# A change to a kernel

A Trainium2 kernel in Tile for eight cores. Each change is traced through the code before it is run; then its result is given, and at the end why.

## The reference

~~~python
import numpy as np
import jax
import jax.numpy as jnp
def _softmax(x, axis=-1):
    return jax.nn.softmax(x, axis=axis)
def _gelu(x):
    return jax.nn.gelu(x, approximate=True)
def _silu(x):
    return jax.nn.silu(x)
def _sigmoid(x):
    return jax.nn.sigmoid(x)
def _layernorm(x, axis=-1, eps=1e-05):
    m = jnp.mean(x, axis=axis, keepdims=True)
    v = jnp.var(x, axis=axis, keepdims=True)
    return (x - m) / jnp.sqrt(v + eps)
def _scatter_add(tgt, idx, src, axis=0):
    return tgt.at[idx].add(src)
def _segment_sum(src, seg, n):
    return jax.ops.segment_sum(src, seg, n)
kernel_name = 'mk_xattn_seq_d1_seqx_r8_24beea'
def setup_float32(seed: int=0):
    np.random.seed(seed)
    _w = jnp.asarray
    def _rec_inputs():
        import jax
        import jax.numpy as jnp
        _rk = jax.random.key(0)
        x = -0.000719 + 1.001 * jax.random.normal(jax.random.fold_in(_rk, 1), (4, 256, 160), jnp.float32)
        _lenS = 256 - jax.random.randint(jax.random.fold_in(_rk, 7), (4,), 0, max(1, 256 // 4) + 1, jnp.int32)
        _lenS2 = 1601 - jax.random.randint(jax.random.fold_in(_rk, 8), (4,), 0, max(1, 1601 // 4) + 1, jnp.int32)
        _ctx_2048P = jax.random.normal(jax.random.fold_in(_rk, 11), (4, 16, 256), jnp.float32)
        _ctx_2048c = jax.random.dirichlet(jax.random.fold_in(_rk, 511), 0.3 * jnp.ones((16,), jnp.float32), (4, 1601))
        _ctx_2048t = jnp.einsum('bsk,bkd->bsd', _ctx_2048c, _ctx_2048P)
        _ctx_2048t = _ctx_2048t * jax.lax.rsqrt(jnp.mean(jnp.square(_ctx_2048t)) + 1e-12) * 0.953939
        ctx_2048 = 0.00257118 + 0.99863 * (_ctx_2048t + 0.3 * jax.random.normal(jax.random.fold_in(_rk, 611), (4, 1601, 256), jnp.float32))
        fside_S_0 = jax.random.uniform(jax.random.fold_in(_rk, 12), (256,), jnp.float32, 0.0, 0.999706)
        return (x, ctx_2048, fside_S_0)
    x, ctx_2048, fside_S_0 = _rec_inputs()
    def _L0_xattn_setup():
        import jax, jax.numpy as jnp
        import numpy as np
        HEADS = 20
        NUM_TOKENS = 4
        IP_SCALE = 1.0
        SEM_SCALE = 0.5
        RESCALE = 1.0
        EPS = 1e-12
        def _l2norm(x, axis=-1):
            n = jnp.sqrt(jnp.sum(x * x, axis=axis, keepdims=True))
            return x / jnp.maximum(n, EPS)
        key = jax.random.key(0)
        ks = jax.random.split(key, 10)
        B, S, C = (2, 128, 160)
        T, E = (81, 256)
        inp = {'hidden_states': jax.random.normal(ks[0], (B, S, C), jnp.float32), 'encoder_hidden_states': jax.random.normal(ks[1], (B, T, E), jnp.float32), 'spatial_mask': jax.random.uniform(ks[2], (S,), jnp.float32), 'W_q': jax.random.normal(ks[3], (C, C), jnp.float32) * C ** (-0.5), 'W_k': jax.random.normal(ks[4], (E, C), jnp.float32) * E ** (-0.5), 'W_v': jax.random.normal(ks[5], (E, C), jnp.float32) * E ** (-0.5), 'W_k_ip': jax.random.normal(ks[6], (E, C), jnp.float32) * E ** (-0.5), 'W_v_ip': jax.random.normal(ks[7], (E, C), jnp.float32) * E ** (-0.5), 'W_out': jax.random.normal(ks[8], (C, C), jnp.float32) * C ** (-0.5), 'b_out': jnp.zeros((C,), jnp.float32)}
        return inp
    _L0_xattn_all = _L0_xattn_setup()
    _L0_xattn_in = {k: v for k, v in _L0_xattn_all.items() if k in ('W_q', 'W_k', 'W_v', 'W_k_ip', 'W_v_ip', 'W_out', 'b_out')}
    del _L0_xattn_all
    return {'x': x, 'ctx_2048': ctx_2048, 'fside_S_0': fside_S_0, 'L0_xattn_W_q': _L0_xattn_in['W_q'], 'L0_xattn_W_k': _L0_xattn_in['W_k'], 'L0_xattn_W_v': _L0_xattn_in['W_v'], 'L0_xattn_W_k_ip': _L0_xattn_in['W_k_ip'], 'L0_xattn_W_v_ip': _L0_xattn_in['W_v_ip'], 'L0_xattn_W_out': _L0_xattn_in['W_out'], 'L0_xattn_b_out': _L0_xattn_in['b_out']}
def reference_float32(x, ctx_2048, fside_S_0, L0_xattn_W_q, L0_xattn_W_k, L0_xattn_W_v, L0_xattn_W_k_ip, L0_xattn_W_v_ip, L0_xattn_W_out, L0_xattn_b_out):
    import jax
    import jax.numpy as jnp
    def _L0_xattn_ref(hidden_states, encoder_hidden_states, spatial_mask, W_q, W_k, W_v, W_k_ip, W_v_ip, W_out, b_out):
        import jax, jax.numpy as jnp
        import numpy as np
        HEADS = 20
        NUM_TOKENS = 4
        IP_SCALE = 1.0
        SEM_SCALE = 0.5
        RESCALE = 1.0
        EPS = 1e-12
        def _l2norm(x, axis=-1):
            n = jnp.sqrt(jnp.sum(x * x, axis=axis, keepdims=True))
            return x / jnp.maximum(n, EPS)
        B, S, C = hidden_states.shape
        H = HEADS
        Dh = C // H
        attn_scale = Dh ** (-0.5)
        residual = hidden_states
        text_ehs = encoder_hidden_states[:, :-NUM_TOKENS]
        ip_ehs = encoder_hidden_states[:, -NUM_TOKENS:]
        def heads(x):
            return x.reshape(B, -1, H, Dh).transpose(0, 2, 1, 3)
        q = heads(hidden_states @ W_q)
        k_t = heads(text_ehs @ W_k)
        v_t = heads(text_ehs @ W_v)
        scores_t = jnp.einsum('bhsd,bhtd->bhst', q, k_t) * attn_scale
        probs_t = jax.nn.softmax(scores_t, axis=-1)
        text_out = jnp.einsum('bhst,bhtd->bhsd', probs_t, v_t)
        text_out = text_out.transpose(0, 2, 1, 3).reshape(B, S, C)
        k_ip = heads(ip_ehs @ W_k_ip)
        v_ip = heads(ip_ehs @ W_v_ip)
        attn_scores = jnp.einsum('bhsd,bhnd->bhsn', q, k_ip) * attn_scale
        qsem = jnp.einsum('bhst,bte->bhse', probs_t, text_ehs)
        qsem = _l2norm(qsem)
        ip_n = _l2norm(ip_ehs)
        sem = jnp.einsum('bhse,bne->bhsn', qsem, ip_n)
        sem = jax.lax.stop_gradient(sem)
        fused = attn_scores + SEM_SCALE * sem
        probs_ip = jax.nn.softmax(fused, axis=-1)
        probs_ip = probs_ip * spatial_mask[None, None, :, None]
        ip_out = jnp.einsum('bhsn,bhnd->bhsd', probs_ip, v_ip)
        ip_out = ip_out.transpose(0, 2, 1, 3).reshape(B, S, C)
        out = text_out + IP_SCALE * ip_out
        out = out @ W_out + b_out
        out = out + residual
        return out / RESCALE
    x = _L0_xattn_ref(x, ctx_2048, fside_S_0, L0_xattn_W_q, L0_xattn_W_k, L0_xattn_W_v, L0_xattn_W_k_ip, L0_xattn_W_v_ip, L0_xattn_W_out, L0_xattn_b_out)
    return x
_drawn_inputs = setup_float32
def setup_float32(seed=0):
    import zlib
    import numpy as np
    out = dict(_drawn_inputs(seed))
    spreads = {'L0_xattn_b_out': (0.0, 0.1)}
    factors = {}
    for name, (base, spread) in spreads.items():
        noise = np.random.default_rng([zlib.crc32(name.encode()), seed]).standard_normal(out[name].shape)
        drawn = base * np.exp(spread * noise) if base else spread * noise
        out[name] = jnp.asarray(drawn.astype(out[name].dtype))
    for name, factor in factors.items():
        out[name] = (out[name] * factor).astype(out[name].dtype)
    return out
def setup_inputs():
    return {k: jnp.asarray(v).astype(jnp.bfloat16) for k, v in setup_float32(0).items()}
def reference(**inputs):
    out = reference_float32(**{k: v.astype(jnp.float32) for k, v in inputs.items()})
    return jax.tree.map(lambda v: v.astype(jnp.bfloat16), out)
~~~

## The kernel

This version passes the check below.

~~~python
import numpy as np
import concourse.bass as bass
import concourse.tile as tile
from concourse import mybir
from concourse.libnrt import PhysicalAddress, get_dma_mask_from_physical, logical_to_physical_core_id
BF = mybir.dt.bfloat16
F32 = mybir.dt.float32
AF = mybir.ActivationFunctionType
OP = mybir.AluOpType
AX = mybir.AxisListType
NG, NJ = 5, 3
NQ = 3
W = 280
UW = 269
SCALE = 8.0 ** -0.5
LN_SCALE = float(2.0 ** 20)
PRE = "ffff a f aa a f a f 22 f a f a 2 a aa 3 aa 3 22 a 2 a 2 3 a 33 3 2 3"
POST = ("3 2 3 2 3 2", "3 3")
LIMIT = 70.0
def input_shard_spec():
    b = ("core_a", "core_b")
    return {"x": (b, None, None), "ctx_2048": (b, None, None),
            "L0_xattn_W_q": (None, "hbm"), "L0_xattn_W_k": (None, "hbm"), "L0_xattn_W_v": (None, "hbm"),
            "L0_xattn_W_k_ip": (None, "hbm"), "L0_xattn_W_v_ip": (None, "hbm"), "L0_xattn_W_out": ("hbm", None)}
def kernel(tc, ins, outs):
    nc = tc.nc
    out = outs[0]
    x, ctx, fs = ins["x"], ins["ctx_2048"], ins["fside_S_0"]
    wq, wk, wv = ins["L0_xattn_W_q"], ins["L0_xattn_W_k"], ins["L0_xattn_W_v"]
    wki, wvi = ins["L0_xattn_W_k_ip"], ins["L0_xattn_W_v_ip"]
    wo, bo = ins["L0_xattn_W_out"], ins["L0_xattn_b_out"]
    from contextlib import ExitStack
    with ExitStack() as es:
        sb = es.enter_context(tc.tile_pool(name="sb", bufs=1))
        wk_pool = es.enter_context(tc.tile_pool(name="wkp", bufs=2))
        ps = es.enter_context(tc.tile_pool(name="ps", bufs=1, space=bass.MemoryType.PSUM))
        vcopy, acopy, pcopy = nc.vector.tensor_copy, nc.scalar.copy, nc.gpsimd.tensor_copy
        def bank(shape, dt=F32, name="bk", tag="ub"):
            return ps.tile(shape, dt, name=name, tag=tag, bufs=2)
        EC = [sb.tile([128, 12, W], BF, name=f"EC{c}") for c in range(2)]
        main = ctx[0, 0:1536, :].rearrange("(p c) e -> p c e", c=12)
        eye = sb.tile([128, 128], BF, name="eye")
        m16 = sb.tile([128, 4, 4], F32, name="m16")
        maskt = sb.tile([128, 4], F32, name="maskt")
        MK = sb.tile([128, 4, 128], BF, name="MK")
        xt = sb.tile([128, 2, 160], BF, name="xt")
        WQ = sb.tile([80, 176], BF, name="WQ")
        WK = sb.tile([128, 176], BF, name="WK")
        WVI = sb.tile([128, 2, 84], BF, name="WVI")
        WKI = sb.tile([128, 176], BF, name="WKI")
        WVP = sb.tile([128, 2, 80], BF, name="WVP")
        WOT = sb.tile([80, 160], BF, name="WOT")
        WW = sb.tile([121, 160], BF, name="WW")
        m80 = sb.tile([80, 10], F32, name="m80")
        eyeh = sb.tile([128, 128], BF, name="eyeh")
        fsb = sb.tile([128, 2], BF, name="fsb")
        tl = sb.tile([65, 256], BF, name="tl")
        ET5 = sb.tile([128, 5, W], BF, name="ET5")
        warm = sb.tile([128, 512], BF, name="warm")
        ones = sb.tile([128, 128], BF, name="ones")
        ET_ = mybir.EngineType
        order = es.enter_context(ExitStack())
        order.enter_context(tc.manual_schedule(engines={ET_.PE, ET_.Activation, ET_.DVE, ET_.Pool}))
        nc.scalar.preload_act_table_set("natural_log_exp_and_others")
        nc.vector.memset(warm[:], 0.0)
        nc.vector.memset(eye[:], 1.0)
        nc.vector.memset(m16[:], 1.0)
        nc.gpsimd.affine_select(eye[:], eye[:], [[-1, 128]], OP.is_equal, 0.0, base=0, channel_multiplier=1)
        nc.gpsimd.affine_select(m16[:], m16[:], [[-8, 4], [-32, 4]], OP.is_ge, 0.0, base=0, channel_multiplier=1)
        nc.gpsimd.affine_select(m16[:], m16[:], [[8, 4], [32, 4]], OP.is_ge, 0.0, base=7, channel_multiplier=-1)
        nc.vector.tensor_reduce(maskt[:], m16[:], AX.X, OP.add)
        vcopy(MK[:], maskt[:].unsqueeze(2).to_broadcast([128, 4, 128]))
        nc.sync.dma_start(out=xt[:], in_=x[0, :, :].rearrange("(i b k) c -> k i b c", b=2, k=2))
        nc.scalar.dma_start(out=EC[0][:, 0:4, 8:264], in_=main[:, 0:4, :])
        nc.gpsimd.dma_start(out=tl[:], in_=ctx[0, 1536:1601, :])
        nc.scalar.dma_start(out=WK[:, 0:160], in_=wk[:, :].rearrange("(p a) c -> p (a c)", a=2))
        nc.sync.dma_start(out=WQ[:, 0:160], in_=wq[:, :].rearrange("(p a) c -> p (a c)", a=2))
        nc.sync.dma_start(out=EC[0][:, 4:8, 8:264], in_=main[:, 4:8, :])
        nc.scalar.dma_start(out=WVI[:, :, 0:80], in_=wv[:, :].rearrange("(p a) c -> p a c", a=2))
        nc.sync.dma_start(out=EC[0][:, 8:12, 8:264], in_=main[:, 8:12, :])
        for j in range(2):
            nc.sync.dma_start(out=ET5[64 * j:64 * j + 64, :, 8:264],
                              in_=ctx[0, 1536:1600, :].unsqueeze(1).to_broadcast([64, 5, 256]))
        nc.sync.dma_start(out=EC[1][:, :, 8:264], in_=main[:, :, :])
        for k in range(2):
            nc.sync.dma_start(out=fsb[64 * k:64 * k + 64], in_=fs[:].rearrange("(i b k) -> k i b", b=2, k=2)[k])
        nc.sync.dma_start(out=WW[120:121, :], in_=bo[:].rearrange("(a c) -> a c", a=1))
        nc.sync.dma_start(out=WKI[:, 0:160], in_=wki[:, :].rearrange("(p a) c -> p (a c)", a=2))
        nc.sync.dma_start(out=WVP[:], in_=wvi[:, :].rearrange("(p a) c -> p a c", a=2))
        nc.sync.dma_start(out=WOT[:], in_=wo[:, :])
        nc.sync.dma_start(out=WW[40:120, :], in_=wo[:, :])
        nc.vector.memset(WQ[:, 160:176], 0.0)
        nc.vector.memset(WK[:, 160:176], 0.0)
        nc.gpsimd.memset(WKI[:, 160:176], 0.0)
        for c in range(2):
            nc.gpsimd.memset(EC[c][:, :, 264:265], 1.0)
        nc.gpsimd.memset(ET5[:, :, 264:265], 1.0)
        nc.gpsimd.memset(ones[:], 4.0)
        nc.gpsimd.memset(m80[:], 1.0)
        nc.gpsimd.affine_select(m80[:], m80[:], [[-8, 10]], OP.is_ge, 0.0, base=0, channel_multiplier=1)
        nc.gpsimd.affine_select(m80[:], m80[:], [[8, 10]], OP.is_ge, 0.0, base=7, channel_multiplier=-1)
        nc.gpsimd.tensor_scalar(eyeh[:], eye[:], 0.5, None, OP.mult)
        lnb = sb.tile([128, 2], F32, name="lnb")
        nc.gpsimd.memset(lnb[:, 0:1], 1e-30)
        nc.gpsimd.memset(lnb[:, 1:2], float(0.5 * np.log(LN_SCALE)))
        def rsqrt(ap):
            nc.scalar.activation(ap, ap, AF.Ln, scale=LN_SCALE, bias=lnb[:, 0:1])
            nc.scalar.activation(ap, ap, AF.Exp, scale=-0.5, bias=lnb[:, 1:2])
        wps = bank([128, 512], F32, "wps", "ua")
        def warmup(k, n):
            for _ in range(k):
                nc.tensor.matmul(wps[:, 0:n], warm[:, 0:128], warm[:, 0:n], start=True, stop=True)
        xT = sb.tile([80, 2, 256], BF, name="xT")
        QR = sb.tile([128, NQ, 256], BF, name="QR")
        QB = [sb.tile([128, 4, 128], BF, name=f"QB_{g}") for g in range(NG)]
        ETs = [sb.tile([128, 2, 4, 128], BF, name=f"ET_{s}") for s in range(NJ)]
        KG = sb.tile([128, NQ, NJ, 128], BF, name="KG")
        VT = sb.tile([128, 12, 84], BF, name="VT")
        def qquads(lo, hi, q_ps, copy=vcopy):
            for q in range(lo, hi):
                for a in range(2):
                    for r in range(4):
                        nc.tensor.matmul(q_ps[32 * r:32 * r + 32, q - lo, :], WQ[:, 80 * a + 32 * q:80 * a + 32 * q + 32],
                                         xT[:, a, :], start=(a == 0), stop=(a == 1), tile_position=(0, 32 * r),
                                         skip_group_check=True)
            return lambda: copy(QR[:, lo:hi, :], q_ps)
        def qmask(g):
            q, m = g // 2, 2 * (g % 2)
            for j in range(2):
                nc.vector.tensor_scalar(QB[g][:].rearrange("p (b j) s -> p b j s", b=2)[:, :, j],
                                        QR[:, q, :].rearrange("p (b s) -> p b s", b=2), maskt[:, m + j:m + j + 1], None, OP.mult)
        def transposes(s, tps, engs, halves=(0, 1)):
            for eh in halves:
                for c in range(4):
                    nc.tensor.transpose(tps[eh][:, c, :], EC[0][:, 4 * s + c, 8:264].rearrange("p (e a) -> p a e", a=2)[:, eh, :], eye[:])
            for eh in halves:
                if engs[eh]:
                    engs[eh](ETs[s][:, eh], tps[eh])
        def kproj(s, q0, q1, copy, tag):
            kp = bank([128, q1 - q0, 128], F32, "kp", tag)
            for q in range(q0, q1):
                for eh in range(2):
                    for r in range(4):
                        nc.tensor.matmul(kp[32 * r:32 * r + 32, q - q0, :], WK[:, 80 * eh + 32 * q:80 * eh + 32 * q + 32],
                                         ETs[s][:, eh, r, :], start=(eh == 0), stop=(eh == 1),
                                         tile_position=(0, 32 * r), skip_group_check=True)
            return lambda: copy(KG[:, q0:q1, s, :], kp[:])
        def slots(e, c0, c1):
            ap = EC[e][:, c0:c1, :]
            return bass.AP(tensor=ap.tensor, offset=ap.offset, ap=[ap.ap[0], [W, c1 - c0], [UW, 2], [1, 8]])
        def vproj(c0, tag):
            vp = bank([128, 2, 84], F32, "vp", tag)
            for i in range(2):
                c = c0 + i
                for eh in range(2):
                    nc.tensor.matmul(vp[:, i, :], ETs[c // 4][:, eh, c % 4, :], WVI[:, eh, :],
                                     start=(eh == 0), stop=(eh == 1))
            def evac():
                vcopy(VT[:, c0:c0 + 2, :], vp[:])
                fill_v(0, c0, c0 + 2)
                fill_ip(0, c0, c0 + 2)
            return evac
        def fill_v(g, c0=0, c1=12):
            pcopy(slots(g % 2, c0, c1), VT[:, c0:c1, 16 * g:16 * g + 16].rearrange("p c (k d) -> p c k d", k=2))
        def fill_ip(c, c0=0, c1=12):
            pcopy(EC[c][:, c0:c1, 265:269], VT[:, c0:c1, 80:84])
        PT, PTT, UB = {}, {}, {}
        def scores(g, s):
            sc = ps.tile([128, 4, 512], F32, name="sc", tag="sc", bufs=1)
            for r in range(4):
                nc.tensor.matmul(sc[:, r, :], KG[32 * r:32 * r + 32, g // 2, s, :],
                                 QB[g][32 * r:32 * r + 32].rearrange("p h s -> p (h s)"),
                                 start=True, stop=True, tile_position=(32 * r, 0))
            pt = wk_pool.tile([128, 4, 4, 128], BF, name="pt", tag="pt", bufs=7)
            nc.scalar.activation(pt[:].rearrange("p r h s -> p r (h s)"), sc[:], AF.Exp, scale=SCALE)
            PT[g, s] = pt
        def ubank(g, j):
            if (g, j) in UB:
                return UB[g, j], False
            UB[g, j] = bank([128, 512], F32, f"ub{j}", "ua" if j < 2 else "ub")
            return UB[g, j], True
        def umain(g, s, heads, stop=False):
            for j in heads:
                ub, first = ubank(g, j)
                e = EC[g % 2]
                o = 0 if j % 2 == 0 else 8
                for c in range(4):
                    nc.tensor.matmul(ub[:, 0:UW], PT[g, s][:, c, j, :], e[:, 4 * s + c, o:o + UW],
                                     start=(first and c == 0), stop=(stop and c == 3))
        def utail(g, heads, stops=()):
            first = {u: ubank(g, u)[1] for u in heads}
            for u in heads:
                j, bk = u % 2, u // 2
                nc.tensor.matmul(UB[g, u][:, 0:UW], PTT["t"][64 * j:64 * j + 61, g, 128 * bk:128 * bk + 128],
                                 ET5[64 * j:64 * j + 61, g, 8 * j:8 * j + UW],
                                 start=first[u], stop=u in stops, tile_position=(64 * j, 0))
        warmup(5, 512)
        xT_ps = bank([80, 2, 2, 128], BF, "xT_ps", "ua")
        for a in range(2):
            for bk in range(2):
                nc.tensor.transpose(xT_ps[:, a, bk, :], xt[:, bk, :].rearrange("p (c a) -> p a c", a=2)[:, a, :], eye[:])
        acopy(xT[:].rearrange("p a (b s) -> p a b s", b=2), xT_ps[:])
        tp0 = [bank([128, 4, 128], BF, "tp0")[:] for _ in range(2)]
        transposes(0, tp0, (vcopy, vcopy))
        qquads(0, 1, bank([128, 1, 256], F32, "q0", "ua")[:], acopy)()
        kproj(0, 0, 1, acopy, "ub")()
        qmask(0)
        tt = bank([128, 2, 66], BF, "tt", "ua")
        for eh in range(2):
            nc.tensor.transpose(tt[:, eh, 0:65], tl[:].rearrange("p (e a) -> p a e", a=2)[:, eh, :], eye[0:65, 0:65])
        ETT = sb.tile([128, 2, 65], BF, name="ETT")
        acopy(ETT[:], tt[:, :, 0:65])
        acopy(WVI[:, :, 80:84], ETT[:, :, 61:65])
        tp1 = bank([128, 2, 4, 128], BF, "tp1")
        transposes(1, [tp1[:, 0], tp1[:, 1]], (vcopy, vcopy))
        qquads(1, 2, bank([128, 1, 256], F32, "q1", "ua")[:], acopy)()
        scores(0, 0)
        ev = vproj(0, "ua"), vproj(2, "ua")
        ev[0]()
        kproj(1, 0, 1, vcopy, "ub")()
        ev[1]()
        tp2 = bank([128, 2, 4, 128], BF, "tp2")
        transposes(2, [tp2[:, 0], tp2[:, 1]], (vcopy, vcopy))
        qquads(2, 3, bank([128, 1, 256], F32, "q2")[:], acopy)()
        vproj(4, "ua")()
        vproj(6, "ua")()
        scores(0, 1)
        kproj(2, 0, 1, vcopy, "ub")()
        vproj(8, "ub")()
        qmask(1)
        umain(0, 0, (0, 1))
        def tails():
            sc = ps.tile([128, 4, 512], F32, name="sc", tag="sc", bufs=1)
            for g in range(NG):
                r, m = g % 4, 2 * (g % 2)
                nc.tensor.matmul(sc[:, r, 256 * (g // 4):256 * (g // 4) + 256],
                                 KTB[32 * r:32 * r + 32, g // 2, m:m + 2].rearrange("p j t -> p (j t)"),
                                 QR[32 * r:32 * r + 32, g // 2, :],
                                 start=True, stop=True, tile_position=(32 * r, 0))
            ptt = sb.tile([128, NG, 256], BF, name="ptt")
            nc.scalar.activation(ptt[:, 0:4], sc[:, :, 0:256], AF.Exp, scale=SCALE)
            nc.scalar.activation(ptt[:, 4], sc[:, 0, 256:512], AF.Exp, scale=SCALE)
            PTT["t"] = ptt
        KTS = sb.tile([128, NQ, 64], BF, name="KTS")
        KTB = sb.tile([128, NQ, 4, 64], BF, name="KTB")
        VTT = sb.tile([128, 80], BF, name="VTT")
        kt_ps = bank([128, NQ, 64], F32, "kt_ps")
        for q in range(NQ):
            for eh in range(2):
                for r in range(4):
                    nc.tensor.matmul(kt_ps[32 * r:32 * r + 32, q, :], WK[:, 80 * eh + 32 * q:80 * eh + 32 * q + 32],
                                     ETT[:, eh, 0:64], start=(eh == 0), stop=(eh == 1),
                                     tile_position=(0, 32 * r), skip_group_check=True)
        vcopy(KTS[:], kt_ps[:])
        nc.vector.tensor_tensor(KTB[:], KTS[:].unsqueeze(2).to_broadcast([128, NQ, 4, 64]),
                                MK[:, :, 0:64].unsqueeze(1).to_broadcast([128, NQ, 4, 64]), OP.mult)
        vproj(10, "ub")()
        scores(0, 2)
        umain(0, 1, (0, 1))
        fill_ip(1)
        fill_v(1)
        vt_ps = bank([128, 84], F32, "vt_ps")
        for eh in range(2):
            for k in range(2):
                nc.tensor.matmul(vt_ps[64 * k:64 * k + 64, :], ETT[:, eh, 0:64], WVI[:, eh, :],
                                 start=(eh == 0), stop=(eh == 1), tile_position=(0, 64 * k), skip_group_check=True)
        vcopy(VTT[:], vt_ps[:, 0:80])
        vcopy(ET5[:, :, 265:269], vt_ps[:, 80:84].unsqueeze(1).to_broadcast([128, 5, 4]))
        for j in range(2):
            pcopy(ET5[:, :, 269 * j:269 * j + 8], VTT[:].rearrange("p (g q) -> p g q", g=5)[:, :, 8 * j:8 * j + 8])
        kproj(0, 1, 3, vcopy, "ub")()
        kproj(1, 1, 3, vcopy, "ub")()
        tails()
        umain(0, 2, (0, 1))
        kproj(2, 1, 3, vcopy, "ub")()
        KB = sb.tile([32, NQ, 4, 4], BF, name="KB")
        VB = sb.tile([80, 10, 4], BF, name="VB")
        SIP = sb.tile([128, 2, 12, 4], F32, name="SIP")
        ETB = sb.tile([128, 128], BF, name="ETB")
        half = sb.tile([128, 2], F32, name="half")
        Y = sb.tile([128, 2, 121], BF, name="Y")
        ipn = sb.tile([128, 4], F32, name="ipn")
        ipm = sb.tile([128, 4], F32, name="ipm")
        SIN = sb.tile([128, 2, 2, 4], F32, name="SIN")
        sq = sb.tile([128, 2, 4], BF, name="sq")
        nc.gpsimd.memset(Y[:, :, 120:121], 0.5)
        nc.gpsimd.tensor_tensor(sq[:], ETT[:, :, 61:65], ETT[:, :, 61:65], OP.mult)
        fsf = sb.tile([128, 2], F32, name="fsf")
        ipb = []
        def ip_setup1():
            b = bank([128, 512], F32, "ips")
            ipb.append(b)
            ki = b[0:32, 0:12].rearrange("p (u n) -> p u n", n=4)
            for q in range(NQ):
                for eh in range(2):
                    nc.tensor.matmul(ki[:, q, :], WKI[:, 80 * eh + 32 * q:80 * eh + 32 * q + 32], ETT[:, eh, 61:65],
                                     start=(eh == 0), stop=(eh == 1), skip_group_check=True)
            for eh in range(2):
                nc.tensor.matmul(b[0:80, 16:20], WVP[:, eh, :], ETT[:, eh, 61:65],
                                 start=(eh == 0), stop=(eh == 1), skip_group_check=True)
            for eh in range(2):
                nc.tensor.matmul(b[:, 48:52], ones[:], sq[:, eh, :], start=(eh == 0), stop=(eh == 1),
                                 skip_group_check=True)
            nc.vector.tensor_tensor(KB[:], ki.unsqueeze(2).to_broadcast([32, NQ, 4, 4]),
                                    maskt[0:32].unsqueeze(1).unsqueeze(3).to_broadcast([32, NQ, 4, 4]), OP.mult)
            nc.vector.tensor_tensor(VB[:], b[0:80, 16:20].unsqueeze(1).to_broadcast([80, 10, 4]),
                                    m80[:].unsqueeze(2).to_broadcast([80, 10, 4]), OP.mult)
            nc.vector.tensor_scalar(ipn[:], b[:, 48:52], 4e-24, None, OP.max)
            vcopy(fsf[:], fsb[:])
        def ip_setup2():
            (b,) = ipb
            sip = b[:, 64:160]
            for bk in range(2):
                for q in range(NQ):
                    nc.tensor.matmul(sip[:, 48 * bk + 16 * q:48 * bk + 16 * q + 16], QR[0:32, q, 128 * bk:128 * bk + 128],
                                     KB[:, q].rearrange("p j n -> p (j n)"), start=True, stop=True, skip_group_check=True)
            nc.vector.tensor_scalar(SIP[:].rearrange("p b h n -> p (b h n)"), sip, SCALE, None, OP.mult)
        def vo_setup():
            b = bank([128, 512], F32, "vo")
            nc.tensor.matmul(b[0:40, 0:160], VB[:].rearrange("p h n -> p (h n)"), WOT[:], start=True, stop=True)
            vcopy(WW[0:40, :], b[0:40, 0:160])
        kmx = sb.tile([128, NQ], F32, name="kmx")
        ktm = sb.tile([128, NQ], F32, name="ktm")
        qmx = sb.tile([128, NQ], F32, name="qmx")
        zz = sb.tile([128, NQ, 16], BF, name="zz")
        flag = sb.tile([1, 1], mybir.dt.int32, name="flag")
        def kbound(q):
            nc.vector.tensor_reduce(kmx[:, q:q + 1], KG[:, q].rearrange("p s t -> p (s t)"), AX.X, OP.max,
                                    apply_absolute_value=True)
        def qbound():
            nc.vector.tensor_reduce(ktm[:], KTS[:], AX.X, OP.max, apply_absolute_value=True)
            nc.vector.tensor_reduce(qmx[:], QR[:], AX.X, OP.max, apply_absolute_value=True)
        def bound():
            nc.vector.tensor_tensor(kmx[:], kmx[:], ktm[:], OP.max)
            nc.vector.tensor_tensor(kmx[:], kmx[:], qmx[:], OP.mult)
            nc.vector.tensor_tensor(zz[:], kmx[:].unsqueeze(2).to_broadcast([128, NQ, 16]),
                                    m16[:].rearrange("p j r -> p (j r)").unsqueeze(1).to_broadcast([128, NQ, 16]), OP.mult)
        def bound2():
            bd = bank([1, 40], F32, "bd", "ub")
            nc.tensor.matmul(bd[:], ones[:, 0:1], zz[:].rearrange("p q n -> p (q n)")[:, 0:40], start=True, stop=True)
            bm = sb.tile([1, 1], F32, name="bm")
            nc.vector.tensor_reduce(bm[:], bd[:], AX.X, OP.max)
            nc.vector.tensor_scalar(flag[:], bm[:], 4.0 * LIMIT / SCALE, None, OP.is_gt)
        US = {}
        def ucopy(g, pr):
            if pr == 0:
                US[g] = wk_pool.tile([128, 2, 1064], F32, name="us", tag="us", bufs=2)
            for j in (2 * pr, 2 * pr + 1):
                b = (j % 2) * UW
                vcopy(US[g][:, pr, b:b + UW], UB[g, j][:, 0:UW])
        def phase(*gens):
            gens = list(gens)
            while gens:
                for z in list(gens):
                    if next(z, 1):
                        gens.remove(z)
        def finalize(g, split=False):
            us = US[g]
            mid = us[:, :, 264:264 + 522].rearrange("p a (b k) -> p a b k", k=261)
            zv = mid[:, :, :, 0]
            ipv = mid[:, :, :, 1:5]
            vv = us[:, :, 0:1060].rearrange("p a (b k) -> p a b k", k=530)[:, :, :, 0:8]
            rz = wk_pool.tile([128, 2, 2], F32, name="rz", tag="rz")
            nsq = wk_pool.tile([128, 2, 2], F32, name="nsq", tag="nsq")
            f = wk_pool.tile([128, 2, 2], F32, name="f", tag="f")
            fu = wk_pool.tile([128, 4, 4], F32, name="fu", tag="fu")
            mx = wk_pool.tile([128, 4], F32, name="mx", tag="mx")
            zi = wk_pool.tile([128, 4], F32, name="zi", tag="zi")
            f4 = fu[:].rearrange("p (a b) n -> p a b n", a=2)
            z4 = zi[:].rearrange("p (a b) -> p a b", a=2)
            if not split:
                nc.vector.reciprocal(rz[:], zv)
                yield 0
            for u in range(4):
                a, b = u // 2, u % 2
                if split and b == 0:
                    nc.vector.reciprocal(rz[:, a], zv[:, a])
                    yield 0
                junk = wk_pool.tile([128, 256], BF, name="junk", tag="junk", bufs=4)
                e0 = 8 if b == 0 else UW
                ev = us[:, a, e0:e0 + 256]
                if split and u == 2:
                    nc.scalar.activation(junk[:], ev, AF.Square, scale=rz[:, a, b:b + 1], accum_out=f[:, a, b:b + 1])
                else:
                    nc.vector.scalar_tensor_tensor(junk[:], ev, rz[:, a, b:b + 1], ev, OP.mult, OP.mult,
                                                   accum_out=nsq[:, a, b:b + 1])
                    yield int(split and u == 1)
            for lo, hi in ((0, 2), (3, 4)) if split else ((0, 4),):
                fl, nl, rl = (t[:].rearrange("p a b -> p (a b)")[:, lo:hi] for t in (f, nsq, rz))
                nc.vector.tensor_tensor(fl, nl, rl, OP.mult)
                yield 0
            nc.vector.tensor_tensor(Y[:, :, 40 + 16 * g:56 + 16 * g].rearrange("p a (b d) -> p a b d", b=2), vv,
                                    rz[:].unsqueeze(3).to_broadcast([128, 2, 2, 8]), OP.mult)
            yield 0
            nc.vector.tensor_tensor(f4, ipv, ipn[:].unsqueeze(1).unsqueeze(1).to_broadcast([128, 2, 2, 4]), OP.mult)
            yield 1
            rsqrt(f[:])
            nc.vector.scalar_tensor_tensor(f[:], f[:], 1e12, rz[:], OP.min, OP.mult)
            yield 0
            nc.vector.tensor_tensor(f4, f4, f[:].unsqueeze(3).to_broadcast([128, 2, 2, 4]), OP.mult)
            yield 0
            nc.vector.tensor_tensor(f4, f4, SIP[:, :, 2 * g:2 * g + 2], OP.add)
            yield 0
            nc.vector.tensor_reduce(mx[:], fu[:], AX.X, OP.max)
            yield 0
            nc.vector.tensor_tensor(fu[:], fu[:], mx[:].unsqueeze(2).to_broadcast([128, 4, 4]), OP.subtract)
            if split:
                nc.scalar.activation(fu[:], fu[:], AF.Exp)
            yield 1
            if not split:
                nc.scalar.activation(fu[:], fu[:], AF.Exp)
            nc.vector.tensor_reduce(zi[:], fu[:], AX.X, OP.add)
            yield 0
            nc.vector.reciprocal(zi[:], zi[:])
            yield 0
            nc.vector.tensor_tensor(z4, z4, fsf[:].unsqueeze(2).to_broadcast([128, 2, 2]), OP.mult)
            yield 0
            nc.vector.tensor_tensor(Y[:, :, 8 * g:8 * g + 8].rearrange("p a (b n) -> p a b n", b=2), f4,
                                    z4.unsqueeze(3).to_broadcast([128, 2, 2, 4]), OP.mult)
            yield 1
        def small():
            return [wk_pool.tile([128, n], F32, name=nm, tag=nm, bufs=5) for nm, n in (("st", 8), ("wl", 4), ("ful", 4))]
        def finalize_last(g, u, tiles, ub, vs, zc, squares):
            st, w, fu = tiles
            bk, h = u // 2, 2 * g + u % 2
            nsq, rz, nm, zi, nsa, lb = (st[:, i:i + 1] for i in range(6))
            nc.vector.reciprocal(rz, ub[:, zc:zc + 1])
            yield 0
            def square(src, acc):
                junk = wk_pool.tile([128, 256], BF, name="junkl", tag="junkl", bufs=2)
                nc.scalar.activation(junk[:, 0:src.shape[-1]], src, AF.Square, scale=rz, accum_out=acc)
            if len(squares) > 1:
                square(squares[0], nsa)
            else:
                square(squares[0], nsq)
                yield 0
                nc.gpsimd.tensor_tensor(nsq, nsq, half[:, 0:1], OP.pow)
            yield 0
            nc.vector.scalar_tensor_tensor(w[:], ub[:, zc + 1:zc + 5], rz, ipm[:], OP.mult, OP.mult)
            yield 0
            nc.vector.tensor_scalar(Y[:, bk, 40 + 8 * h:48 + 8 * h], vs, rz, None, OP.mult)
            yield 0
            if len(squares) > 1:
                nc.vector.tensor_scalar(lb, nsa, LN_SCALE, 1e-30, OP.mult, OP.add)
                yield 0
                square(squares[1], nsq)
                yield 0
                nc.scalar.activation(nsq, nsq, AF.Ln, scale=LN_SCALE, bias=lb)
                nc.scalar.activation(nsq, nsq, AF.Exp, scale=-0.5, bias=lnb[:, 1:2])
                yield 0
            nc.vector.scalar_tensor_tensor(w[:], nsq.to_broadcast([128, 4]), 1e12, w[:], OP.min, OP.mult)
            yield 0
            nc.vector.tensor_tensor_reduce(fu[:], w[:], SIN[:, bk, u % 2, :], 1.0, 3e38, OP.add, OP.min, nm)
            yield 0
            if len(squares) > 1:
                nc.scalar.activation(fu[:], fu[:], AF.Exp, scale=-1.0, bias=nm, accum_out=zi)
            else:
                nc.scalar.activation(fu[:], fu[:], AF.Exp, scale=-1.0, bias=nm)
                yield 0
                nc.vector.tensor_reduce(zi, fu[:], AX.X, OP.add)
            yield 0
            nc.vector.reciprocal(zi, zi)
            yield 0
            nc.vector.scalar_tensor_tensor(Y[:, bk, 4 * h:4 * h + 4], fu[:], zi, fsf[:, bk:bk + 1].to_broadcast([128, 4]),
                                           OP.mult, OP.mult)
            yield 0
        def finalize_pair(g):
            rz, nsq, nm, zi = (wk_pool.tile([128, 2], F32, name=nm, tag=nm) for nm in ("prz", "pnq", "pnm", "pzi"))
            w = wk_pool.tile([128, 2, 4], F32, name="pw", tag="pw")
            fu = wk_pool.tile([128, 2, 4], F32, name="pfu", tag="pfu")
            b24 = [128, 2, 4]
            for u, (e0, zc) in enumerate(((8, 264), (0, 256))):
                junk = wk_pool.tile([128, 256], BF, name="junkl", tag="junkl", bufs=2)
                nc.vector.reciprocal(rz[:, u:u + 1], UB[g, u][:, zc:zc + 1])
                nc.scalar.activation(junk[:], UB[g, u][:, e0:e0 + 256], AF.Square, scale=rz[:, u:u + 1],
                                     accum_out=nsq[:, u:u + 1])
                yield 0
            nc.gpsimd.tensor_tensor(nsq[:], nsq[:], half[:], OP.pow)
            yield 0
            for u, zc in enumerate((264, 256)):
                nc.vector.scalar_tensor_tensor(w[:, u], UB[g, u][:, zc + 1:zc + 5], rz[:, u:u + 1], ipm[:], OP.mult, OP.mult)
                yield 0
            for u, vc in enumerate((0, 261)):
                h = 2 * g + u
                nc.vector.tensor_scalar(Y[:, 0, 40 + 8 * h:48 + 8 * h], UB[g, u][:, vc:vc + 8], rz[:, u:u + 1], None, OP.mult)
                yield 0
                if u == 0:
                    nc.vector.scalar_tensor_tensor(w[:], nsq[:].unsqueeze(2).to_broadcast(b24), 1e12, w[:], OP.min, OP.mult)
                    yield 0
            for u in range(2):
                nc.vector.tensor_tensor_reduce(fu[:, u], w[:, u], SIN[:, 0, u, :], 1.0, 3e38, OP.add, OP.min, nm[:, u:u + 1])
                yield 0
            nc.vector.tensor_tensor(fu[:], fu[:], nm[:].unsqueeze(2).to_broadcast(b24), OP.subtract)
            yield 0
            nc.scalar.activation(fu[:], fu[:], AF.Exp, scale=-1.0)
            yield 0
            nc.vector.tensor_reduce(zi[:], fu[:], AX.X, OP.add)
            yield 0
            nc.vector.reciprocal(zi[:], zi[:])
            yield 0
            nc.vector.scalar_tensor_tensor(Y[:, 0, 8 * g:8 * g + 8].rearrange("p (u n) -> p u n", n=4), fu[:], fsf[:, 0:1],
                                           zi[:].unsqueeze(2).to_broadcast(b24), OP.mult, OP.mult)
            yield 0
        A, B = (0, 1), (2, 3)
        every = [sb.tile([128, 2, 2, 320], BF, name=f"every{b}") for b in range(2)]
        total = [sb.tile([128, 2, 320], BF, name=f"total{b}") for b in range(2)]
        mine = [sb.tile([64, 2, 160], BF, name=f"mine{b}") for b in range(2)]
        umain(0, 0, B)
        scores(1, 0)
        utail(0, A, A)
        ucopy(0, 0)
        kbound(0)
        kbound(1)
        umain(0, 1, B)
        umain(0, 2, (2,))
        scores(1, 1)
        umain(0, 2, (3,))
        qmask(2)
        utail(0, B, B)
        ucopy(0, 1)
        fill_v(2)
        place = {1: {"0A1": (1, 2), "0B1": (2, 0), "2A0": (2, 1)},
                 2: {"0A0": (2, 2), "0B0": (3, 0), "1B1": (3, 1), "2B1": (3, 2)},
                 3: {"1A1": (4, 0), "1B0": (4, 1), "2B0": (4, 2)}}
        fz = None
        for g in range(1, NG - 1):
            def block(j, units, stop=False):
                for u in units:
                    umain(g, j, (u,), stop)
                    at = place[g].get(f"{j}{'AABB'[u]}{u % 2}")
                    if at:
                        scores(*at)
            block(0, A)
            if g == 1:
                ip_setup1()
            if g == 2:
                vo_setup()
                bound2()
            if g == 1:
                rsqrt(ipn[:])
            if g > 1:
                phase(fz)
            block(1, A)
            if g == 1:
                ip_setup2()
            before, fz = fz, finalize(g - 1)
            phase(fz)
            if g + 2 < NG:
                qmask(g + 2)
            if g == 1:
                kbound(2)
                qbound()
                bound()
            if g == 2:
                nc.gpsimd.tensor_scalar(ipm[:], ipn[:], -1.0, None, OP.mult)
                nc.gpsimd.tensor_scalar(SIN[:], SIP[:, :, 8:10], -1.0, None, OP.mult)
                nc.gpsimd.memset(ETB[:], 0.0)
                nc.gpsimd.memset(half[:], -0.5)
                pcopy(ETB[64:125, :], ET5[64:125, 0, 8:136])
                for e in every:
                    nc.gpsimd.memset(e[:], 0.0)
            block(0, B)
            if g > 1:
                phase(before)
            utail(g, A + B)
            block(1, B)
            block(2, A, True)
            ucopy(g, 0)
            if g == NG - 2:
                new = finalize(g, True)
                phase(fz, new)
            block(2, B, True)
            ucopy(g, 1)
            if g + 2 < NG:
                fill_v(g + 2)
            else:
                old, fz = fz, new
        g = NG - 1
        tiles = {u: small() for u in (2, 3)}
        umain(g, 0, A)
        umain(g, 1, A)
        utail(g, A + (2,))
        u3, _ = ubank(g, 3)
        nc.tensor.matmul(u3[:, 0:141], PTT["t"][64:125, g, 128:256], ET5[64:125, g, 136:277], start=True, stop=False,
                         tile_position=(64, 0))
        umain(g, 2, A, True)
        for s in range(NJ):
            umain(g, s, (2,), s == 2)
        for c in range(12):
            nc.tensor.matmul(u3[:, 0:141], PT[g, c // 4][:, c % 4, 3, :], EC[0][:, c, 136:277], start=False, stop=(c == 11))
        u3b = bank([128, 128], F32, "u3b", "ua")
        for c in range(12):
            nc.tensor.matmul(u3b[:], PT[g, c // 4][:, c % 4, 3, :], EC[0][:, c, 8:136], start=(c == 0), stop=False)
        nc.tensor.matmul(u3b[:], PTT["t"][:, g, 128:256], ETB[:], start=False, stop=True)
        u2 = UB[g, 2]
        gens = dict(f=fz, a=finalize_pair(g),
                    **{"2": finalize_last(g, 2, tiles[2], u2, u2[:, 0:8], 264, (u2[:, 8:264],)),
                       "3": finalize_last(g, 3, tiles[3], u3, u3[:, 133:141], 128, (u3[:, 0:128], u3b[:]))})
        def steps(seq):
            for ch in seq.replace(" ", ""):
                next(gens[ch])
        phase(fz, old)
        steps(PRE)
        yT = sb.tile([121, 2, 128], BF, name="yT")
        yT0 = bank([121, 128], BF, "yt0", "ua")
        def turn0():
            nc.tensor.transpose(yT0[:], Y[:, 0, :], eye[:])
            acopy(yT[:, 0, :], yT0[:])
        turn0()
        big = nc.values_load(flag[0:1, 0:1], min_val=0, max_val=1)
        with tc.If(big > 0, preferred_fallthrough_block=True):
            KGF = sb.tile([128, 20, 448], BF, name="KGF")
            QBF = sb.tile([128, 20, 128], BF, name="QBF")
            VTF = sb.tile([128, 13, 2, 80], BF, name="VTF")
            qi = sb.tile([128, 128], BF, name="qi")
            ki = sb.tile([128, 448], BF, name="ki")
            P = sb.tile([128, 4, 384], BF, name="P")
            Pt = sb.tile([128, 64], BF, name="Pt")
            PF = sb.tile([128, 13, 128], BF, name="PF")
            rzf = sb.tile([128, 20], F32, name="rzf")
            nf = sb.tile([128, 20], F32, name="nf")
            mf = sb.tile([128, 20], F32, name="mf")
            wf = sb.tile([128, 20, 4], F32, name="wf")
            vf = sb.tile([128, 20, 8], F32, name="vf")
            kf = KGF[:].rearrange("p (b h) t -> p b h t", b=2)
            for q in range(NQ):
                n = min(4, 10 - 4 * q)
                for out_, in_ in ((kf[:, :, 4 * q:4 * q + n, 0:384], KG[:, q].rearrange("p s t -> p (s t)")),
                                  (kf[:, :, 4 * q:4 * q + n, 384:448], KTS[:, q, :])):
                    vcopy(out_, in_.unsqueeze(1).unsqueeze(1).to_broadcast([128, 2, n, in_.shape[-1]]))
            for g in range(NG):
                vcopy(QBF[:].rearrange("p (b h) t -> p b h t", b=2)[:, :, 2 * g:2 * g + 2],
                      QB[g][:].rearrange("p (b j) t -> p b j t", b=2))
            vcopy(VTF[:, 0:12], VT[:, :, 0:80].unsqueeze(2).to_broadcast([128, 12, 2, 80]))
            vcopy(VTF[:, 12], VTT[:].unsqueeze(1).to_broadcast([128, 2, 80]))
            nc.vector.memset(Pt[:], 0.0)
            with tc.For_i(0, 20, 1) as i:
                vcopy(qi[:], QBF[:].rearrange("p i t -> p (i t)")[:, bass.ds(i * 128, 128)])
                vcopy(ki[:], KGF[:].rearrange("p i t -> p (i t)")[:, bass.ds(i * 448, 448)])
                vcopy(EC[0][:, :, 0:8], VTF[:, 0:12].rearrange("p c b o -> p c (b o)")[:, :, bass.ds(i * 8, 8)])
                vcopy(ET5[:, 0, 0:8], VTF[:, 12].rearrange("p b o -> p (b o)")[:, bass.ds(i * 8, 8)])
                sc = ps.tile([128, 4, 512], F32, name="scf", tag="sc", bufs=1)
                for r in range(4):
                    nc.tensor.matmul(sc[:, r, 0:445], qi[32 * r:32 * r + 32], ki[32 * r:32 * r + 32, 0:445],
                                     start=True, stop=True, tile_position=(32 * r, 0))
                nm = wk_pool.tile([128, 1], F32, name="nmf", tag="nmf")
                nc.vector.tensor_reduce(nm[:], sc[:, :, 0:445], AX.XY, OP.max, negate=True)
                nc.vector.tensor_scalar(nm[:], nm[:], SCALE, None, OP.mult)
                nc.scalar.activation(P[:], sc[:, :, 0:384], AF.Exp, scale=SCALE, bias=nm[:])
                nc.scalar.activation(Pt[:, 0:61], sc[:, 0, 384:445], AF.Exp, scale=SCALE, bias=nm[:])
                pp = ps.tile([128, 4, 1024], BF, name="pp", tag="sc", bufs=1)
                for c in range(12):
                    nc.tensor.transpose(pp[:, c // 4, 128 * (c % 4):128 * (c % 4) + 128],
                                        P[:, c % 4, 128 * (c // 4):128 * (c // 4) + 128], eye[:])
                nc.tensor.transpose(pp[0:64, 3, 0:128], Pt[:], eye[:])
                acopy(PF[:, 0:12, :].rearrange("p (b c) s -> p b (c s)", b=3), pp[:, 0:3, 0:512])
                acopy(PF[0:64, 12, :], pp[0:64, 3, 0:128])
                ue = bank([128, 512], F32, "ue", "ub")
                for c in range(13):
                    n = 128 if c < 12 else 61
                    nc.tensor.matmul(ue[:, 0:UW], PF[0:n, c, :], EC[0][:, c, 0:UW] if c < 12 else ET5[0:n, 0, 0:UW],
                                     start=(c == 0), stop=(c == 12))
                rz = wk_pool.tile([128, 1], F32, name="rzi", tag="rzi")
                nq = wk_pool.tile([128, 1], F32, name="nqi", tag="nqi")
                junk = wk_pool.tile([128, 256], BF, name="junkl", tag="junkl", bufs=2)
                nc.vector.reciprocal(rz[:], ue[:, 264:265])
                nc.scalar.activation(junk[:], ue[:, 8:264], AF.Square, scale=rz[:], accum_out=nq[:])
                vcopy(rzf[:, bass.ds(i, 1)], rz[:])
                vcopy(nf[:, bass.ds(i, 1)], nq[:])
                nc.vector.scalar_tensor_tensor(wf[:].rearrange("p i n -> p (i n)")[:, bass.ds(i * 4, 4)], ue[:, 265:269],
                                               rz[:], ipn[:], OP.mult, OP.mult)
                nc.vector.tensor_scalar(vf[:].rearrange("p i d -> p (i d)")[:, bass.ds(i * 8, 8)], ue[:, 0:8],
                                        rz[:], None, OP.mult)
            rsqrt(nf[:])
            nc.vector.tensor_scalar(nf[:], nf[:], 1e12, None, OP.min)
            vcopy(tiles[2][2][:], wf[:, 18])
            vcopy(tiles[3][0][:, 0:1], nf[:, 19:20])
            nc.vector.tensor_scalar(tiles[3][1][:], wf[:, 19], -1.0, None, OP.mult)
            b20 = [128, 20, 4]
            nc.vector.tensor_tensor(wf[:], wf[:], nf[:].unsqueeze(2).to_broadcast(b20), OP.mult)
            nc.vector.tensor_tensor(wf[:].rearrange("p (b h) n -> p b h n", b=2), wf[:].rearrange("p (b h) n -> p b h n", b=2),
                                    SIP[:, :, 0:10], OP.add)
            nc.vector.tensor_reduce(mf[:], wf[:], AX.X, OP.max)
            nc.vector.tensor_tensor(wf[:], wf[:], mf[:].unsqueeze(2).to_broadcast(b20), OP.subtract)
            nc.scalar.activation(wf[:], wf[:], AF.Exp)
            nc.vector.tensor_reduce(mf[:], wf[:], AX.X, OP.add)
            nc.vector.reciprocal(mf[:], mf[:])
            for bk in range(2):
                h = slice(10 * bk, 10 * bk + 10)
                nc.vector.tensor_scalar(mf[:, h], mf[:, h], fsf[:, bk:bk + 1], None, OP.mult)
                nc.vector.tensor_tensor(Y[:, bk, 0:40].rearrange("p (h n) -> p h n", n=4), wf[:, h],
                                        mf[:, h].unsqueeze(2).to_broadcast([128, 10, 4]), OP.mult)
                vcopy(Y[:, bk, 40:120].rearrange("p (h d) -> p h d", d=8), vf[:, h])
            turn0()
        fin = ps.tile([128, 4, 512], F32, name="fin", tag="sc", bufs=1)
        yT1 = bank([121, 128], BF, "yt1", "ub")
        o0 = fin[0:64, 0:2, 0:160]
        o1 = [bank([64, 160], F32, f"o1{k}", t)[:] for k, t in enumerate(("ua", "ub"))]
        o = [[o0[:, k, :] for k in range(2)], o1]
        def base(bk):
            for k in range(2):
                nc.tensor.matmul(o[bk][k], eyeh[:, 64 * k:64 * k + 64], xt[:, bk, :], start=True, stop=False)
        def project(bk):
            for k in range(2):
                nc.tensor.matmul(o[bk][k], yT[:, bk, 64 * k:64 * k + 64], WW[:], start=False, stop=True)
        base(0)
        base(1)
        project(0)
        steps(POST[0])
        acopy(mine[0][:], o0)
        steps(POST[1])
        nc.tensor.transpose(yT1[:], Y[:, 1, :], eye[:])
        vcopy(yT[:, 1, :], yT1[:])
        project(1)
        for k in range(2):
            (vcopy, acopy)[k](mine[1][:, k, :], o1[k])
        with tc.collective(replica_groups=[list(range(8))], shared_outs=[e[:] for e in every], sems=2) as cc:
            for bk in range(2):
                for arm in tc.SwitchCoreId([ET_.Pool]):
                    def core(r):
                        return logical_to_physical_core_id(arm.logical - arm.logical % 8 + r, arm.node_id_4, trn_type="TRN2")
                    rank, root = arm.logical % 8, core(0)
                    pa = PhysicalAddress.from_phys(root, node_id=arm.node_id_4)
                    p0 = 64 * (rank // 2 % 2)
                    cc.remote_dma(every[bk][p0:p0 + 64, rank // 4, rank % 2, :], mine[bk][:].rearrange("p k o -> p (k o)"),
                                  remote_sem=cc.sems[bk], pid=pa.pnc, routing_id=pa.rid,
                                  dma_engine_mask=get_dma_mask_from_physical(arm.pa.phys, root))
                    if rank == 0:
                        cc.wait_inc(cc.sems[bk], sum(bin(get_dma_mask_from_physical(core(r), root)).count("1")
                                                     for r in range(8)), acquire=[every[bk][:]])
        for bk in range(2):
            for hb in range(2):
                nc.vector.tensor_tensor(total[bk][:, hb, :], every[bk][:, hb, 0, :], every[bk][:, hb, 1, :], OP.add)
                (nc.sync, nc.scalar)[hb].dma_start(
                    out=out[2 * hb:2 * hb + 2, :, :].rearrange("b (i t k) o -> t (b i) (k o)", t=2, k=2)[bk],
                    in_=total[bk][:, hb, :])
        order.close()
~~~

## The check

Each version is built for the chip and then run in the instruction-level simulator with its race detector on. The run must end, and the outputs must be finite and agree with the reference within bounds. A version can fail by a data race, a semaphore race, a deadlock, NaN or inf, wrong values, a read of memory that it has not written, or a refusal by the build. The simulator fills memory that was never written with NaN and refuses most reads of bytes that still belong to an earlier tile. Tile gives a tile its slot at its first write; tiles of one tag take their slots in the order in which the code first writes them, while other ready work may be reordered; a deadlock over slots is found when the kernel is built.

## Change 1, to the kernel above

~~~diff
--- before.py
+++ after.py
@@ -14,7 +14,7 @@
 UW = 269
 SCALE = 8.0 ** -0.5
 LN_SCALE = float(2.0 ** 20)
-PRE = "ffff a f aa a f a f 22 f a f a 2 a aa 3 aa 3 22 a 2 a 2 3 a 33 3 2 3"
+PRE = "ffff a f aa f a f 22 f a f a 2 a aa 3 aa 3 22 a 2 a 2 3 a 33 33 2 3"
 POST = ("3 2 3 2 3 2", "3 3")
 LIMIT = 70.0
 def input_shard_spec():
@@ -431,6 +431,8 @@
                 nc.scalar.activation(junk[:, 0:src.shape[-1]], src, AF.Square, scale=rz, accum_out=acc)
             if len(squares) > 1:
                 square(squares[0], nsa)
+                yield 0
+                nc.vector.tensor_scalar(lb, nsa, LN_SCALE, 1e-30, OP.mult, OP.add)
             else:
                 square(squares[0], nsq)
                 yield 0
@@ -441,11 +443,10 @@
             nc.vector.tensor_scalar(Y[:, bk, 40 + 8 * h:48 + 8 * h], vs, rz, None, OP.mult)
             yield 0
             if len(squares) > 1:
-                nc.vector.tensor_scalar(lb, nsa, LN_SCALE, 1e-30, OP.mult, OP.add)
-                yield 0
                 square(squares[1], nsq)
                 yield 0
                 nc.scalar.activation(nsq, nsq, AF.Ln, scale=LN_SCALE, bias=lb)
+                yield 0
                 nc.scalar.activation(nsq, nsq, AF.Exp, scale=-0.5, bias=lnb[:, 1:2])
                 yield 0
             nc.vector.scalar_tensor_tensor(w[:], nsq.to_broadcast([128, 4]), 1e12, w[:], OP.min, OP.mult)
@@ -673,7 +674,6 @@
                                         rz[:], None, OP.mult)
             rsqrt(nf[:])
             nc.vector.tensor_scalar(nf[:], nf[:], 1e12, None, OP.min)
-            vcopy(tiles[2][2][:], wf[:, 18])
             vcopy(tiles[3][0][:, 0:1], nf[:, 19:20])
             nc.vector.tensor_scalar(tiles[3][1][:], wf[:, 19], -1.0, None, OP.mult)
             b20 = [128, 20, 4]
@@ -683,6 +683,7 @@
             nc.vector.tensor_reduce(mf[:], wf[:], AX.X, OP.max)
             nc.vector.tensor_tensor(wf[:], wf[:], mf[:].unsqueeze(2).to_broadcast(b20), OP.subtract)
             nc.scalar.activation(wf[:], wf[:], AF.Exp)
+            vcopy(tiles[2][2][:], wf[:, 18])
             nc.vector.tensor_reduce(mf[:], wf[:], AX.X, OP.add)
             nc.vector.reciprocal(mf[:], mf[:])
             for bk in range(2):
~~~

### Trace

1. The diff, hunk by hunk.
 - `PRE`: one `a` goes after `aa`, and the lone `3` after `33` becomes `33`.
 - `finalize_last`, long branch: the `lb` computation moves to just after `square(squares[0], nsa)`, behind a new `yield 0`.
 - Same branch: the old `lb` line and its yield go, and a yield appears between the Ln and Exp activations.
 - Fallback: `vcopy(tiles[2][2][:], wf[:, 18])` leaves its old place.
 - Fallback: it returns after `nc.scalar.activation(wf[:], wf[:], AF.Exp)`.
 No pool tag, bank or shape changes.

2. Generator `3`: do its steps still reach the end? Before the change its segments were reciprocal, square 0, `w`, Y values, `lb`, square 1, Ln with Exp, min/mult, reduce with `nm`, Exp, reciprocal, Y: 12. The old `PRE` holds seven `3` and `POST` holds three plus two, so 12. After it: reciprocal, square 0, `lb`, `w`, Y values, square 1, Ln, Exp, min/mult, reduce, Exp, reciprocal, Y: 13. The new `PRE` has 3, 3, 3, 33, 33, 3 = 8, and 8 + 5 = 13. The count matches, and `PRE` still ends after the Exp that finishes `nsq`.

3. Is the early `lb` sound? `nsa` is written by ScalarE through `accum_out` in segment 2 and read by VectorE in segment 3. `lb` is `st` column 5, `nsa` is column 4, and Ln reads `lb` in segment 7, traced after its writer. The operands are SBUF fp32 columns with immediates. Ln and Exp remain in order on `nsq`, with nothing between them writing it, because `2` has its own `st`.

4. Generator `2` (one square): reciprocal, square, pow, `w`, Y values, min/mult, reduce, Exp, sum, reciprocal, Y = 11. `PRE` has 22, 2, 22, 2, 2, 2 = 8, and `POST` has 3. The total is 11. The boundary lies after the Exp that leaves `fu`, so `POST` begins by summing `fu`.

5. Fallback copy: does `fu` receive what `POST` expects? `POST` sums exponentials, and `wf[:, 18]` after the Exp is block 1, head 8, which is `u = 2`. The copy reads `wf` after its writer in program order. For `u = 3`, `POST` starts with min/mult on `nsq` and `w`, which are still copied from `nf` and `-wf`. The moved copy therefore supplies the stage that is wanted.

6. Generator `f`: the old string has ffff plus five single `f`, which is 9. The new one also has ffff plus five, so 9. It is unaffected.

7. Generator `a` is the one that lost a step. Segments of `finalize_pair(4)`: reciprocal with square for u = 0 (1) and u = 1 (2); pow (3); `w` for u = 0 (4) and u = 1 (5); Y values u = 0 (6); min/mult (7); Y values u = 1 (8); two reduces (9, 10); subtract (11); Exp (12); sum (13); reciprocal (14); and `Y[:, 0, 8 * g:8 * g + 8]` (15). None of these yields was removed by the diff.

8. The `a` calls. Old: a 1, aa 3, a 4, a 5, a 6, a 7, a 8, aa 10, aa 12, a 13, a 14, a 15. New: a 1, aa 3, a 4, a 5, a 6, a 7, aa 9, aa 11, a 12, a 13, a 14. `POST` is "3 2 3 2 3 2" and "3 3", with no `a`. `phase(fz, old)` does not receive this generator. Segment 15 is never traced.

9. Who else writes `Y[:, 0, 32:40]` before `turn0()`? `finalize(g)` for g = 0 to 3 writes columns 0:32 there and 40:104. `finalize_pair` segments 6 and 8 write 104:112 and 112:120. The `finalize_last` calls write block 1, since `u // 2` is 1. The memset covers column 120 only. The fallback writes 0:40 only inside the `If`, after the first `turn0()`. Those eight columns have no earlier writer.

10. `nc.tensor.transpose(yT0[:], Y[:, 0, :], eye[:])` reads all 121 columns. `Y` is its own tile in a `bufs=1` pool, and columns 32:40 hold the simulator's NaN fill. The rows 32:40 of `yT` then enter `project(0)` and would spoil block 0 of every core.

11. Forecast: the changes to `3`, `lb` and the fallback close. The dropped `a` is certain on every schedule: the first transpose of `Y` block 0 reads never-written bytes, ahead of any NaN in the output. The NaN label is the nearest rival, since those bytes are NaN-filled.

Verdict before the run: it reads memory that it has not written, or goes out of bounds (chance of passing: 3 in 100).

### Result

The version produced NaN or inf.

~~~text
concourse.bass_interp.WorkerFailure: Worker process crashed during simulation: 1 (exit code 1), 2 (exit code 1), 3 (exit code 1), 4 (exit code 1), 5 (exit code 1), 6 (exit code 1), 7 (exit code 1), 8 (exit code 1)
Worker 1 raised bass_rust.NonfiniteError: yt0_1118 has 1024 nan elements, 6.6115702479338845%
(The other workers' errors are in this exception's `raised`, and on stderr.)
~~~

## Trying a fix

Steps 7 to 10 already found this: the shortened `PRE` gives `a` 14 calls for 15 segments. The message's `yt0_1118` is `yT0`, and its 1024 NaN elements are the 8 rows 32:40 times 128 columns, 6.61% of 121 * 128. A repair can supply the fifteenth call.

~~~diff
--- before.py
+++ after.py
@@ -15,5 +15,5 @@
 SCALE = 8.0 ** -0.5
 LN_SCALE = float(2.0 ** 20)
-PRE = "ffff a f aa f a f 22 f a f a 2 a aa 3 aa 3 22 a 2 a 2 3 a 33 33 2 3"
+PRE = "ffff a f aa a f a f 22 f a f a 2 a aa 3 aa 3 22 a 2 a 2 3 a 33 33 2 3"
 POST = ("3 2 3 2 3 2", "3 3")
 LIMIT = 70.0
~~~

With the `a` back after `aa`, `finalize_pair` reaches its write of `Y[:, 0, 32:40]` before `turn0()`. Generators `2`, `3` and `f` keep 8, 8 and 9 calls. The last reads of `UB[4, 0]` and `UB[4, 1]` still precede the second square of `3`, so the `ua` slots close no cycle. No tile or bank is added. The remaining risk is a fault of the new `lb` order that the NaN hid, which looks small. Chance of passing: 95 in 100.

The patched version passed the check.

The run confirms that the fifteenth call of `a` was what was missing, and that no second fault stopped this check; the patched version was not run on a chip. It cures the fault: the last segment of `finalize_pair(4)` is emitted again. The patch gives up only the dropped letter and keeps the other hunks. By the same count, an `a` at the end of `PRE`, still before `turn0()`, would also emit that segment (not run). No run tested the moved `lb`, the split or the fallback copy alone.

## Why change 1 failed

The deciding rule comes from the code: a generator's instructions exist only if `next` reaches them, and nothing checks that a generator has been run to its end. Before the change, the letters of `PRE` alone kept the last write of `Y` block 0 in the kernel.

The NaN fill is the simulator's. On a chip the harm is real and not only a checker's objection (not run): the image-prompt probabilities of heads 8 and 9 in block 0 are never stored, so `project(0)` multiplies leftover SBUF bytes by `WW` unless the fallback branch rewrites `Y`.

The trace in hindsight. The cause was right, but the predicted symptom was not. Steps 7 to 9 decided it, and recounted, they hold. So do the counts of steps 2, 4 and 6.

The verdict's label is wrong, "it reads memory that it has not written, or goes out of bounds": the run stopped with `NonfiniteError` on the transpose's result. Step 11 was right that the transpose reads never-written bytes, but it ranked the NaN label only as "the nearest rival". That choice between two labels was a guess.

The patched version keeps the moved `lb`, the split Ln and Exp and the moved fallback copy. It passes with the first two in place. Whether the fallback branch ran is not shown.

To carry over. When a change edits a schedule string that drives generators, or the yields of a generator so driven, count each generator's segments against its letters over all strings, including generators whose body was not edited, and find what the last segment writes.
